# A change to a kernel

A Trainium2 kernel in raw Bass. Each change is traced through the code before it is run; then its result is given, and at the end why.

## The inputs

From the reference program:

~~~python
kernel_name = 'mk_prb_d1_jaxref_r8_2837e1'
~~~

The reference program's inputs, by name, type and shape:

~~~text
L0_attn_hidden_states: float32 [8, 512, 128]
L0_attn_Wq: float32 [128, 128]
L0_attn_bq: float32 [128]
L0_attn_Wk: float32 [128, 128]
L0_attn_bk: float32 [128]
L0_attn_Wv: float32 [128, 128]
L0_attn_bv: float32 [128]
L0_attn_Wo: float32 [128, 128]
L0_attn_bo: float32 [128]
L0_attn_Wpk: float32 [128, 128]
L0_attn_bpk: float32 [128]
L0_attn_Wpq: float32 [128, 128]
L0_attn_bpq: float32 [128]
L0_attn_rel_emb: float32 [64, 128]
L0_attn_ln_g: float32 [128]
L0_attn_ln_b: float32 [128]
L0_ffn_router_w: float32 [8, 128]
L0_ffn_w1_w: float32 [8, 512, 128]
L0_ffn_w1_b: float32 [8, 512]
L0_ffn_w2_w: float32 [8, 128, 512]
L0_ffn_w2_b: float32 [8, 128]
L0_ffn_wg_w: float32 [8, 512, 128]
L0_ffn_wg_b: float32 [8, 512]
~~~

## The kernel

This version passes the check below. Parts that the changes do not touch are left out, as marked.

~~~python
from contextlib import ExitStack
import numpy as np
import concourse.bass as bass
from concourse import mybir
F32 = mybir.dt.float32
BF16 = mybir.dt.bfloat16
ALU = mybir.AluOpType
ACT = mybir.ActivationFunctionType
AX = mybir.AxisListType.X
P = 128
B, S, H = 8, 512, 128
NH, HD = 16, 8
NT = S // P
SPAN = 32
NPOS = 2 * SPAN
E, F = 8, 512
NF = F // P
EPS = 1e-5
SCALE = 1.0 / float(np.sqrt(np.float32(HD * 3)))
SEQ_A = (0, 0, 1, 1, 0, 2)
SEQ_B = (0, 1, 0, 1, 2, 0)
KR = len(SEQ_A) * HD
REC_ROWS = KR + 3
REC_Q, REC_K63, REC_K0, REC_K = 0, 1, 2, 3
BLK = 64
BAND_HI = 57
BAND_LO = 64
# ... lines 28 to 36 stand in the diff
LAG = 3
def bucket_rows():
    rel = np.arange(-(S - 1), S)
    mid = SPAN // 2
    a = np.where((rel < mid) & (rel > -mid), mid - 1, np.abs(rel)).astype(np.float32)
    lg = np.ceil(np.log(a / np.float32(mid)) / np.float32(np.log((2 * SPAN - 1) / mid))
                 * np.float32(mid - 1)) + mid
    b = np.where(a <= mid, rel, lg * np.sign(rel)).astype(np.int32)
    return np.clip(b + SPAN, 0, NPOS - 1)
def constants():
    rows = bucket_rows()
    at = lambda delta: rows[delta + S - 1]
    assert all(at(d) == NPOS - 1 for d in range(BAND_HI + 1, S)) and all(at(-d) == 0 for d in range(BAND_LO, S))
    pick_k = np.zeros((NPOS, NB + 2), np.float32)
    pick_q = np.zeros((NPOS, NB + 2), np.float32)
    for t in range(NB):
        pick_k[at(BAND_HI - t), t] += 1
        pick_q[at(t - BAND_LO), t] += 1
    pick_k[NPOS - 1, :NB] -= 1
    pick_q[NPOS - 1, :NB] -= 1
    for m in (pick_k, pick_q):
        m[NPOS - 1, NB] = 1
        m[0, NB + 1] = 1
    headmask = (np.arange(H)[:, None] // HD == np.arange(NH)[None, :]).astype(np.float32)
    before = np.broadcast_to(np.tril(np.ones((E, E), np.float32), -1).reshape(1, E * E), (P, E * E))
    return {"ident": np.eye(P, dtype=np.float32), "pick_k": pick_k, "pick_q": pick_q,
            "headmask": headmask, "before": np.ascontiguousarray(before)}
def chain(eng, sem, base, total):
    count = [0]
    def step(ins, wait=True):
        count[0] += 1
        assert count[0] <= total
        ins.then_inc(sem, 1)
        if wait:
            eng.wait_ge(sem, base + count[0])
    return step
def wait_apart(eng, passed, *waits):
    for sem, value in waits:
        eng.wait_ge(sem, value)
    eng.sem_inc(passed, 1)
def build(nc, a):
    with ExitStack() as top:
        dram = lambda name, shape, dt=F32: nc.dram_tensor(name, shape, dt, kind="Internal").ap()
        scratch = {
            "rec": dram("rec", [B * NH, REC_ROWS, 4 * S], BF16),
            "tab": dram("tab", [NH, KR, 2 * NB], BF16),
# ... lines 83 to 89 stand in the diff
        sb_top = lambda name, shape, dt=F32: top.enter_context(nc.sbuf_tensor(name, shape, dt))
        ident = sb_top("ident_sb", [P, P])
        setup_and_project(nc, a, scratch, ident)
        experts(nc, a, scratch)
        attention(nc, scratch, ident)
        output(nc, a, scratch, ident)
def setup_and_project(nc, a, scratch, ident):
    rec, tab = scratch["rec"], scratch["tab"]
    with ExitStack() as ctx:
        sb = lambda name, shape, dt=F32: ctx.enter_context(nc.sbuf_tensor("a_" + name, shape, dt))
        psb = lambda name: ctx.enter_context(nc.psum_tensor("a_ps_" + name, [P, S], F32))
        sem = lambda name: ctx.enter_context(nc.semaphore("a_" + name))
# ... lines 102 to 106 left out
        before = sb("before", [P, E * E])
        headmask = sb("headmask", [P, NH])
        pick = {n: sb(n, [NPOS, NB + 2]) for n in ("pick_k", "pick_q")}
        rel = sb("rel", [NPOS, H])
        ones = sb("ones", [P, 3 * S], BF16)
        zeros = sb("zeros", [P, NT * PITCH])
# ... lines 113 to 130 left out
        far = sb("far", [2 * NH, S])
        farr = sb("farr", [2 * NH, S])
        farp = sb("farp", [2 * NH, 3, S], BF16)
        val = sb("val", [P, NH, NT, HD])
# ... lines 135 to 140 left out
        loaded, inited, xloaded, stored, ones_ready = (sem(n) for n in
                                                       ("loaded", "inited", "xloaded", "stored", "ones_ready"))
        dch, rstd_in, rstd_out, xn_ready = sem("dch"), sem("rstd_in"), sem("rstd_out"), sem("xn_ready")
        xnt_ps, xnt_ready, qk_ps, vl_ps, k_ready, far_ps, far_out = (sem(n) for n in (
            "xnt_ps", "xnt_ready", "qk_ps", "vl_ps", "k_ready", "far_ps", "far_out"))
        X_ready, high, rest, middle, low = (sem(n) for n in ("X_ready", "high", "rest", "middle", "low"))
        fhigh, frest, fmiddle, flow = (sem(n) for n in ("fhigh", "frest", "fmiddle", "flow"))
        val_ready, lg_ready, ex_ready, gt_ready, gt_ps, gts_ready = (sem(n) for n in (
            "val_ready", "lg_ready", "ex_ready", "gt_ready", "gt_ps", "gts_ready"))
        re_ready, ret_ps, ret_ready, pos_ps, pos_ready, tab_ps, tab_ready = (sem(n) for n in (
            "re_ready", "ret_ps", "ret_ready", "pos_ps", "pos_ready", "tab_ps", "tab_ready"))
        srstd_in, srstd_out, tables = sem("srstd_in"), sem("srstd_out"), sem("tables")
        sch, passed = sem("sch"), sem("passed")
        loads = [(ident[:, :], a["ident"]), (router[:, :], a["router_t"]), (before[:, :], a["before"]),
                 (headmask[:, :], a["headmask"]), (rel[:, :], a["rel_emb"])]
        loads += [(w[n][:, :], a[n]) for n in names]
        loads += [(bc[n][:, :], a[n]) for n in bc]
# ... lines 158 to 164 stand in the diff
        @block.sync
        def _(sp):
# ... lines 167 to 173 stand in the diff
            for o in (REC_Q, REC_K):
                sp.dma_start(rec[:, KR:REC_ROWS, o * S:(o + 1) * S],
                             ones[:, :].rearrange("p (r s) -> p r s", r=3)).then_inc(inited, 16)
            sp.wait_ge(tables, 5)
            for g in range(6):
                for o, seq in ((0, SEQ_B), (1, SEQ_A)):
                    sp.dma_start(tab.rearrange("h (g d) c -> g h d c", d=HD)[g, :, :, o * NB:(o + 1) * NB],
                                 tabp[:, seq[g], o, :]).then_inc(inited, 16)
            with sp.Fori(0, B) as b:
                sp.dma_start(x[:, :, :], a["x"][bass.ds(b, 1)].rearrange("o (t p) c -> p (o t) c", p=P)
                             ).then_inc(xloaded, 16)
                rec_b = rec[bass.ds(b * NH, NH)]
                sp.wait_ge(xnt_ready, b + 1)
                sp.dma_start(scratch["xnt"][bass.ds(b, 1)].rearrange("o p s -> (o p) s"), xnt[:, :]).then_inc(stored, 16)
                sp.wait_ge(val_ready, b + 1)
                sp.dma_start(scratch["val"][bass.ds(b, 1)].rearrange("o p c -> (o p) c"),
                             val[:, :, :, :].rearrange("p h t d -> p (h t d)")).then_inc(stored, 16)
                sp.wait_ge(gts_ready, b + 1)
                sp.dma_start(scratch["gate"][:, bass.ds(b * S, S)].rearrange("e (t k) -> t e k", t=NT),
                             gts[:, :]).then_inc(stored, 16)
                sp.wait_ge(flow, b + 1)
                for p in range(3):
                    for f in range(2):
                        sp.dma_start(rec_b[:, KR + p, (1 + f) * S:(2 + f) * S],
                                     farp[f * NH:(f + 1) * NH, p, :]).then_inc(stored, 16)
                wait_apart(sp, passed, (low, b + 1))
                for g in range(6):
                    rows = slice(g * HD, (g + 1) * HD)
                    sp.dma_start(rec_b[:, rows, 0:S], XP[:, SEQ_A[g], 0, :]).then_inc(stored, 16)
                    sp.dma_start(rec_b[:, rows, S:4 * S],
                                 XP[:, SEQ_B[g], 1:4, :].rearrange("p o s -> p (o s)")).then_inc(stored, 16)
                wait_apart(sp, passed, (stored, (b + 1) * (16 * STORES)))
            sp.wait_ge(inited, 16 * (n_init + n_tab))
        @block.gpsimd
        def _(pool):
# ... lines 209 to 218 left out
        def _(pe):
            pe.wait_ge(loaded, NLOAD)
            pe.wait_ge(re_ready, 1)
            nc.tensor.transpose(ps_x[:, 0:NPOS], re[:, :], ident[0:NPOS, 0:NPOS]).then_inc(ret_ps, 1)
# ... lines 223 to 227 left out
            nc.tensor.matmul(ps_l[:, 0:NB + 2], pos[:, 1, :], pick["pick_q"][:, :], start=True, stop=True).then_inc(tab_ps, 1)
            pe.wait_ge(tables, 5)
            with pe.Fori(0, B) as b:
                pe.wait_ge(xn_ready, b + 1)
                for t in range(NT):
                    last = nc.tensor.transpose(ps_x[:, t * P:(t + 1) * P], xn[:, t, :], ident[:, :])
                last.then_inc(xnt_ps, 1)
                pe.wait_ge(xnt_ready, b + 1)
                for t in range(NT):
                    tok = xnt[:, t * P:(t + 1) * P]
                    nc.tensor.matmul(ps_l[:, t * E:(t + 1) * E], tok, router[:, :], start=True, stop=True)
                    last = nc.tensor.matmul(ps_v[:, t * H:(t + 1) * H], tok, w["Wv"][:, :], start=True, stop=True)
                last.then_inc(vl_ps, 1)
# ... lines 241 to 246 left out
                nc.tensor.transpose(ps_g[0:NT * E, 0:P], gt[:, :, :].rearrange("p t e -> p (t e)"),
                                    ident[:, :]).then_inc(gt_ps, 1)
        @block.scalar
        def _(act):
            act.wait_ge(ret_ps, 1)
            nc.scalar.activation(ret[:, :], ps_x[:, 0:NPOS], ACT.Copy).then_inc(ret_ready, 1)
            act.wait_ge(tables, 5)
            with act.Fori(0, B) as b:
                act.wait_ge(xnt_ps, b + 1)
                nc.scalar.activation(xnt[:, :], ps_x[:, :], ACT.Copy).then_inc(xnt_ready, 1)
# ... lines 257 to 264 left out
                nc.scalar.activation(XP[:, 0], X[:, :, :], ACT.Copy).then_inc(high, 1)
                act.wait_ge(far_ps, b + 1)
                nc.scalar.activation(far[:, :], ps_w[0:2 * NH, :], ACT.Copy).then_inc(far_out, 1)
                act.wait_ge(far_out, b + 1)
                nc.scalar.activation(farp[:, 0, :], far[:, :], ACT.Copy).then_inc(fhigh, 1)
                act.wait_ge(rest, b + 1)
                nc.scalar.activation(XP[:, 1], XR[:, :, :], ACT.Copy).then_inc(middle, 1)
# ... lines 272 to 277 left out
        def _(dve):
# ... lines 279 to 312 left out
            with dve.Fori(0, B) as b:
# ... lines 314 to 322 left out
                for t in range(NT):
                    ins = nc.vector.tensor_scalar(xn[:, t, :], x[:, t, :], mv[:, t, 0:1], rs[:, t:t + 1],
# ... lines 325 to 342 left out
                flat = lambda m: m[:, :, :, :].rearrange("p t e f -> p t (e f)")
# ... lines 344 to 357 left out
def experts(nc, a, scratch):
    with ExitStack() as ctx:
        sb = lambda name, shape, dt=F32: ctx.enter_context(nc.sbuf_tensor("m_" + name, shape, dt))
        psb = lambda name: ctx.enter_context(nc.psum_tensor("m_ps_" + name, [P, S], F32))
        sem = lambda name: ctx.enter_context(nc.semaphore("m_" + name))
# ... lines 363 to 376 left out
        loaded, xloaded, ys = sem("loaded"), sem("xloaded"), sem("ys")
        zeroed, acc_set = sem("zeroed"), sem("acc_set")
        g_ready, u_ready, ge_ready, h_ready = sem("g_ready"), sem("u_ready"), sem("ge_ready"), sem("h_ready")
        part_ready, summed = sem("part_ready"), sem("summed")
        h_used, passed = sem("h_used"), sem("passed")
# ... lines 382 to 386 left out
        def _(sp):
            for dst, src in loads:
                sp.dma_start(dst, src).then_inc(loaded, 16)
            with sp.Fori(0, B) as b:
                sp.dma_start(xnt[:, :], scratch["xnt"][bass.ds(b, 1)].rearrange("o p s -> (o p) s")).then_inc(xloaded, 16)
# ... lines 392 to 394 left out
                sp.dma_start(scratch["yt"][bass.ds(b, 1)].rearrange("o p s -> (o p) s"), acc[:, :]).then_inc(ys, 16)
                wait_apart(sp, passed, (ys, (b + 1) * 16))
        @block.tensor
        def _(pe):
            pe.wait_ge(loaded, 16 * len(loads))
            with pe.Fori(0, B) as b:
                pe.wait_ge(xloaded, (b + 1) * 32)
                def up(k):
                    e, f = divmod(k, NF)
                    at = slice(f * P, (f + 1) * P)
                    if k >= 2:
                        pe.wait_ge(ge_ready, b * K + k - 1)
                    nc.tensor.matmul(ps_g[k % 2][:, :], wg[:, e, at], xnt[:, :], start=True, stop=True).then_inc(g_ready, 1)
                    if k >= 2:
                        pe.wait_ge(h_ready, b * K + k - 1)
                    nc.tensor.matmul(ps_u[k % 2][:, :], w1[:, e, at], xnt[:, :], start=True, stop=True).then_inc(u_ready, 1)
# ... lines 411 to 423 left out
        def _(act):
# ... lines 425 to 433 left out
        def _(dve):
# ... lines 435 to 454 left out
        def _(pool):
# ... lines 456 to 458 left out
            with pool.Fori(0, B) as b:
# ... lines 460 to 462 left out
                    pool.wait_ge(part_ready, b * E + e + 1)
                    nc.gpsimd.tensor_tensor(acc[:, :], acc[:, :], part[:, e % 2, :], ALU.add).then_inc(summed, 1)
                    pool.wait_ge(summed, b * E + e + 1)
                pool.wait_ge(ys, (b + 1) * 16)
def attention(nc, scratch, ident):
    rec, tab, skew = scratch["rec"], scratch["tab"], scratch["skew"]
    with ExitStack() as ctx:
# ... lines 470 to 485 stand in the diff
        cout = sb("cout", [P, NT, GH * HD])
# ... lines 487 to 496 stand in the diff
        pv_done, o_sb, o_t, c_ready = sem("pv_done"), sem("o_sb"), sem("o_t"), sem("c_ready")
        r_ready, passed = sem("r_ready"), sem("passed")
# ... lines 499 to 550 stand in the diff
            def store_ctx(g):
                b, hg = g // (NH // GH), g % (NH // GH)
# ... lines 553 to 636 stand in the diff
                                     start=False, stop=False, skip_group_check=True)
# ... lines 638 to 799 stand in the diff
        psb = lambda name: ctx.enter_context(nc.psum_tensor("d_ps_" + name, [P, S], F32))
        sem = lambda name: ctx.enter_context(nc.semaphore("d_" + name))
        wo = sb("wo", [P, H])
        cin = [sb(f"cin{i}", [P, NT, H]) for i in range(2)]
        yt = [sb(f"yt{i}", [P, S]) for i in range(2)]
        x = [sb(f"x{i}", [P, NT, H]) for i in range(2)]
        ct = sb("ct", [P, S])
        res = [sb(f"res{i}", [P, NT, H]) for i in range(2)]
        ps_c = [psb(f"c{i}") for i in range(2)]
        ps_r = [psb(f"r{i}") for i in range(2)]
        w_in, c_t, ct_ready, r_ready, res_ready = (sem(n) for n in ("w_in", "c_t", "ct_ready", "r_ready", "res_ready"))
        ins_ = [sem(f"in{i}") for i in range(2)]
        outs = [sem(f"out{i}") for i in range(2)]
# ... lines 813 to 815 left out
        def _(sp):
            sp.dma_start(wo[:, :], a["Wo"]).then_inc(w_in, 16)
            def load(b, i):
                one = bass.ds(b, 1)
# ... lines 820 to 822 left out
            def store(b, i):
                sp.wait_ge(res_ready, b + 1)
                sp.dma_start(a["out"][bass.ds(b, 1)].rearrange("o (t p) c -> p (o t) c", p=P), res[i][:, :, :]).then_inc(outs[i], 16)
# ... lines 826 to 835 left out
        def _(pe):
            pe.wait_ge(w_in, 16)
            with pe.Fori(0, N2) as u:
                for i in range(2):
                    pe.wait_ge(ins_[i], (u + 1) * 48)
                    for t in range(NT):
                        ins = nc.tensor.transpose(ps_c[i][:, t * P:(t + 1) * P], cin[i][:, t, :], ident[:, :])
                    ins.then_inc(c_t, 1)
                    pe.wait_ge(ct_ready, u * 2 + i + 1)
                    for t in range(NT):
                        at = slice(t * P, (t + 1) * P)
                        nc.tensor.matmul(ps_r[i][:, at], ct[:, at], wo[:, :], start=True, stop=False, skip_group_check=True)
                        ins = nc.tensor.matmul(ps_r[i][:, at], yt[i][:, at], ident[:, :], start=False, stop=True,
                                               is_transpose=True, skip_group_check=True)
                    ins.then_inc(r_ready, 1)
        @block.scalar
        def _(act):
            with act.Fori(0, N2) as u:
                for i in range(2):
                    act.wait_ge(c_t, u * 2 + i + 1)
                    nc.scalar.activation(ct[:, :], ps_c[i][:, :], ACT.Copy).then_inc(ct_ready, 1)
        @block.vector
        def _(dve):
            def add(b, i):
                dve.wait_ge(r_ready, b + 1)
# ... lines 861 to 868 left out
def kernel(**inputs):
# ... lines 870 to 874 left out
    rows = lambda v: np.broadcast_to(v.reshape(1, H), (P, H))
# ... lines 876 to 895 left out
~~~

## The check

Each version is built for the chip and then run in the instruction-level simulator with its race detector on. The run must end, and the outputs must be finite and agree with the reference within bounds. A version can fail by a data race, a semaphore race, a deadlock, NaN or inf, wrong values, a read of memory that it has not written, or a refusal by the build. The simulator fills memory that was never written with NaN and refuses most reads of bytes that still belong to an earlier tile.

## Change 1, to the kernel above

~~~diff
--- before.py
+++ after.py
@@ -28,9 +28,10 @@
 NB = BAND_HI + BAND_LO + 1
 TAIL = 2 * BLK - 1 - BAND_LO
 WROW = NB + TAIL
-PITCH = 256
+PITCH = 264
 WIN = 3 * BLK
 QOFF = BAND_LO - BAND_HI
+KSTART = QOFF + TAIL
 BW = S + 2 * BLK
 GH = 4
 NG = B * NH // GH
@@ -83,7 +84,7 @@
             "xnt": dram("xnt", [B, P, S]),
             "gate": dram("gate", [E, B * S]),
             "val": dram("val", [B, P, NH * NT * HD]),
-            "skew": dram("skew", [2, 2, NT * P * PITCH]),
+            "skew": dram("skew", [GH, 2, NT * P * PITCH]),
             "ctx": dram("ctx", [B, S, H]),
             "yt": dram("yt", [B, P, S]),
         }
@@ -158,7 +159,7 @@
         loads += [(col[n][:, :], a[n + "_col"]) for n in col]
         loads += [(pick[n][:, :], a[n]) for n in pick]
         NLOAD = 16 * len(loads)
-        n_init = 4 + 2
+        n_init = 2 * GH + 2
         n_tab = 2 * 6
         STORES = 12 + 6 + 1 + 1 + 1
         block = ctx.enter_context(nc.Block())
@@ -167,7 +168,7 @@
             for dst, src in loads:
                 sp.dma_start(dst, src).then_inc(loaded, 16)
             sp.wait_ge(ones_ready, 2)
-            for slot in range(2):
+            for slot in range(GH):
                 for term in range(2):
                     dst = scratch["skew"][slot, term].rearrange("(t p c) -> p t c", t=NT, p=P)
                     sp.dma_start(dst, zeros[:, :].rearrange("p (t c) -> p t c", t=NT)).then_inc(inited, 16)
@@ -470,16 +471,15 @@
         sb = lambda name, shape, dt=F32: ctx.enter_context(nc.sbuf_tensor("c_" + name, shape, dt))
         psb = lambda name: ctx.enter_context(nc.psum_tensor("c_ps_" + name, [P, S], F32))
         sem = lambda name: ctx.enter_context(nc.semaphore("c_" + name))
-        recs = [sb(f"rec{j}", [REC_ROWS, 4 * S], BF16) for j in range(GH)]
-        tabs = [sb(f"tab{j}", [KR, 2 * NB], BF16) for j in range(GH)]
-        cq = [sb(f"cq{j}", [P, NT, WROW]) for j in range(2)]
-        ck = [sb(f"ck{j}", [P, NT, WROW]) for j in range(2)]
-        pq = [sb(f"pq{j}", [P, NT, BW]) for j in range(2)]
-        pk = [sb(f"pk{j}", [P, NT, PITCH]) for j in range(2)]
+        recs = [sb(f"rec{i}", [REC_ROWS, GH, 4 * S], BF16) for i in range(2)]
+        tabs = [sb(f"tab{i}", [KR, GH, 2 * NB], BF16) for i in range(2)]
+        terms = [sb(f"terms{i}", [P, 2, NT, WROW]) for i in range(2)]
+        wide = [sb(f"wide{j}", [P, 2, NT, BW]) for j in range(GH)]
         prob = sb("prob", [P, 4, S])
-        probt = sb("probt", [P, GH, NT, S])
+        probt = [sb(f"probt{i}", [P, GH, NT, S]) for i in range(2)]
         low = sb("low", [P, 16])
-        rsum, rinv = sb("rsum", [P, GH, NT]), sb("rinv", [P, GH, NT])
+        rsum = sb("rsum", [P, GH, NT])
+        rinv = [sb(f"rinv{i}", [P, GH, NT]) for i in range(2)]
         vin = sb("vin", [P, GH * NT, HD])
         vz = sb("vz", [P, GH * NT, 32])
         osb = sb("osb", [P, S])
@@ -487,10 +487,10 @@
         ps_c, ps_o = psb("c"), psb("o")
         ps_s = [psb(f"s{i}") for i in range(4)]
         ps_t = [psb(f"t{i}") for i in range(2)]
-        rec_in = [sem(f"rec_in{j}") for j in range(GH)]
-        skew_out = [sem(f"skew_out{j}") for j in range(2)]
-        skew_in = [sem(f"skew_in{j}") for j in range(2)]
-        cleared, v_in, v_ready, ctx_out = sem("cleared"), sem("v_in"), sem("v_ready"), sem("ctx_out")
+        rec_in = [sem(f"rec_in{i}") for i in range(2)]
+        skew_out = [sem(f"skew_out{j}") for j in range(GH)]
+        skew_in = [sem(f"skew_in{j}") for j in range(GH)]
+        cleared, corners, v_in, v_ready, ctx_out = (sem(n) for n in ("cleared", "corners", "v_in", "v_ready", "ctx_out"))
         cq_ps, ck_ps, cq_sb, ck_sb, tails = sem("cq_ps"), sem("ck_ps"), sem("cq_sb"), sem("ck_sb"), sem("tails")
         s_ready, m_ready, p_ready, t_ready = sem("s_ready"), sem("m_ready"), sem("p_ready"), sem("t_ready")
         evac = {"dve": sem("evac_dve"), "act": sem("evac_act")}
@@ -499,52 +499,65 @@
         TILES = GH * NT
         on_dve = [t for t in range(TILES) if t % NT == 1]
         on_act = [t for t in range(TILES) if t not in on_dve]
+        PV_AT = (2, 4, 6, 8)
+        OUT_AT, FLIP_AT, NORM_AT = 9, 11, 12
         def evacuated(eng, g, t):
             who, mine = ("dve", on_dve) if t in on_dve else ("act", on_act)
             eng.wait_ge(evac[who], g * len(mine) + mine.index(t) + 1)
-        def head(t):
-            return t // NT
-        def previous(g, t, back):
-            return (g, t - back) if t >= back else (g - 1, t - back + TILES)
+        def after(G):
+            return G[0] + 1, 1 - G[1]
+        def before(G):
+            return G[0] - 1, 1 - G[1]
+        def back(G, t, by):
+            return (G, t - by) if t >= by else (before(G), t - by + TILES)
+        def ahead(G, j, by):
+            return (G, j + by) if j + by < GH else (after(G), j + by - GH)
+        def groups(eng, run):
+            run((0, 0), True, False)
+            with eng.Fori(0, NG // 2 - 1) as u:
+                run((u * 2 + 1, 1), False, False)
+                run((u * 2 + 2, 0), False, False)
+            run((NG - 1, 1), False, True)
         block = ctx.enter_context(nc.Block())
-        def ahead(g, j, by):
-            return (g, j + by) if j + by < GH else (g + 1, j + by - GH)
-        def groups(eng, run):
-            run(0, True, False)
-            with eng.Fori(1, NG - 1) as g:
-                run(g, False, False)
-            run(NG - 1, False, True)
         @block.sync
         def _(sp):
-            def load_rec(g, j):
-                n = g * GH + j
-                sp.dma_start(recs[j][:, 0:3 * S], rec[bass.ds(n, 1), :, 0:3 * S].rearrange("o r c -> (o r) c")).then_inc(rec_in[j], 16)
-                sp.dma_start(recs[j][0:KR, 3 * S:4 * S], rec[bass.ds(n, 1), 0:KR, 3 * S:4 * S].rearrange("o r c -> (o r) c")
-                             ).then_inc(rec_in[j], 16)
-                hg = n % NH
-                sp.dma_start(tabs[j][:, :], tab[bass.ds(hg, 1)].rearrange("o r c -> (o r) c")).then_inc(rec_in[j], 16)
-            def write_skew(g, j):
-                slot = j % 2
-                sp.wait_ge(tails, (g * GH + j + 1) * 2)
-                for term, (src, off) in enumerate(((cq[slot], QOFF), (ck[slot], 1))):
-                    for half in range(2):
-                        flat = skew[slot, term]
-                        dst = bass.AP(flat.tensor, flat.offset + half * BLK * PITCH + off,
-                                      [[PITCH + 1, BLK], [P * PITCH, NT], [1, WROW]])
-                        sp.dma_start(dst, src[half * BLK:(half + 1) * BLK, :, :]).then_inc(skew_out[slot], 16)
-            def read_skew(g, j):
-                slot = j % 2
-                wait_apart(sp, passed, (skew_out[slot], (g * 2 + j // 2 + 1) * 64))
+            def load_rec(G):
+                g, side = G
+                mine = rec[bass.ds(g * GH, GH)].rearrange("h r c -> r h c")
+                into = recs[side]
+                hg = g % (NH // GH)
+                sp.dma_start(tabs[side][:, :, :], tab[bass.ds(hg * GH, GH)].rearrange("h r c -> r h c")).then_inc(rec_in[side], 16)
+                sp.dma_start(into[:, :, 0:S], mine[:, :, 0:S]).then_inc(rec_in[side], 16)
+                sp.dma_start(into[0:KR, :, 3 * S:4 * S], mine[0:KR, :, 3 * S:4 * S]).then_inc(rec_in[side], 16)
+                sp.dma_start(into[:, :, S:3 * S], mine[:, :, S:3 * S]).then_inc(rec_in[side], 16)
+            def write_skew(G, j, fresh=False):
+                g = G[0]
+                wait_apart(sp, passed, (tails, (g * GH + j + 1) * 2))
+                if not fresh:
+                    sp.wait_ge(skew_in[j], g * 64)
                 for half in range(2):
+                    flat = skew[j, 0]
+                    dst = bass.AP(flat.tensor, flat.offset + half * BLK * PITCH + QOFF,
+                                  [[PITCH + 1, BLK], [P * PITCH, 2 * NT], [1, WROW]])
                     rows = slice(half * BLK, (half + 1) * BLK)
-                    src = skew[slot, 0].rearrange("(t p c) -> p t c", t=NT, p=P)[rows, :, 0:WIN]
-                    whole = pq[slot][rows, :, :]
-                    dst = bass.AP(whole.tensor, whole.offset + half * BLK,
-                                  [list(whole.ap[0]), [BW + P, NT], [1, WIN]])
-                    sp.dma_start(dst, src).then_inc(skew_in[slot], 16)
-                    src = skew[slot, 1].rearrange("(t p c) -> p t c", t=NT, p=P)[rows, :, BLK:BLK + WIN]
-                    sp.dma_start(pk[slot][rows, :, half * BLK:half * BLK + WIN], src).then_inc(skew_in[slot], 16)
-            def load_v(g):
+                    sp.dma_start(dst, terms[j % 2][rows, :, :, :].rearrange("p a t c -> p (a t) c")).then_inc(skew_out[j], 16)
+            def read_skew(G, j, fresh=False):
+                g = G[0]
+                if not fresh:
+                    wait_apart(sp, passed, (s_ready, (g - 1) * TILES + (j + 1) * NT))
+                    wait_apart(sp, passed, (m_ready, (g - 1) * TILES + (j + 1) * NT))
+                wait_apart(sp, passed, (skew_out[j], (g + 1) * 32))
+                for half in range(2):
+                    for term in range(2):
+                        flat = skew[j, term]
+                        src = bass.AP(flat.tensor, flat.offset + half * BLK * PITCH + term * KSTART,
+                                      [[PITCH, BLK], [P * PITCH, NT], [1, WIN]])
+                        whole = wide[j][half * BLK:(half + 1) * BLK, term, :, :]
+                        dst = bass.AP(whole.tensor, whole.offset + half * BLK,
+                                      [list(whole.ap[0]), [BW + P, NT], [1, WIN]])
+                        sp.dma_start(dst, src).then_inc(skew_in[j], 16)
+            def load_v(G):
+                g = G[0]
                 b, hg = g // (NH // GH), g % (NH // GH)
                 sp.dma_start(vin[:, :, :], scratch["val"][bass.ds(b, 1), :, bass.ds(hg * (GH * NT * HD), GH * NT * HD)]
                              .rearrange("o p (c d) -> (o p) c d", d=HD)).then_inc(v_in, 16)
@@ -553,84 +566,95 @@
                 dst = scratch["ctx"][bass.ds(b, 1), :, bass.ds(hg * (GH * HD), GH * HD)]
                 sp.wait_ge(c_ready, g + 1)
                 sp.dma_start(dst.rearrange("o (t p) c -> p (o t) c", p=P), cout[:, :, :]).then_inc(ctx_out, 16)
-            for j in range(GH):
-                load_rec(0, j)
-            load_v(0)
-            write_skew(0, 0)
-            write_skew(0, 1)
-            sp.wait_ge(cleared, 4)
-            read_skew(0, 0)
-            read_skew(0, 1)
-            sp.wait_ge(skew_in[0], 64)
-            write_skew(0, 2)
-            def run(g, first, last):
+            load_rec((0, 0))
+            for j in range(3):
+                write_skew((0, 0), j, True)
+            sp.wait_ge(corners, GH)
+            for j in range(2):
+                sp.wait_ge(cleared, j + 1)
+                read_skew((0, 0), j, True)
+            def run(G, first, last):
+                g = G[0]
+                if not last:
+                    if not first:
+                        wait_apart(sp, passed, (s_ready, g * TILES))
+                    load_rec(after(G))
                 for j in range(GH):
                     if not last or j + 2 < GH:
-                        sp.wait_ge(s_ready, g * TILES + (j + 1) * NT)
-                        sp.wait_ge(m_ready, g * TILES + (j + 1) * NT)
-                        read_skew(*ahead(g, j, 2))
-                    if not last:
-                        load_rec(g + 1, j)
-                    if j == 1 and not first:
+                        if first and j < 2:
+                            sp.wait_ge(cleared, j + 3)
+                        read_skew(*ahead(G, j, 2), fresh=first and j < 2)
+                    if not last or j + 3 < GH:
+                        write_skew(*ahead(G, j, 3), fresh=first and j == 0)
+                    if j == 1:
+                        if not first:
+                            wait_apart(sp, passed, (v_ready, g + 1))
+                        load_v(G)
+                    if j == 3 and not first:
                         store_ctx(g - 1)
-                    if j == 2 and not last:
-                        wait_apart(sp, passed, (v_ready, g + 2))
-                        load_v(g + 1)
-                    if not last or j + 3 < GH:
-                        g3, j3 = ahead(g, j, 3)
-                        wait_apart(sp, passed, (skew_in[j3 % 2], (g3 * 2 + j3 // 2) * 64))
-                        write_skew(g3, j3)
             groups(sp, run)
             store_ctx(NG - 1)
             sp.wait_ge(ctx_out, 16 * NG)
         @block.gpsimd
         def _(pool):
+            for m in wide:
+                for i in range(NT):
+                    nc.gpsimd.memset(m[:, 1, i, i * P:i * P + BLK], 0.0)
+                    ins = nc.gpsimd.memset(m[:, 1, i, i * P + WIN:i * P + WIN + BLK], 0.0)
+                ins.then_inc(corners, 1)
             nc.gpsimd.memset(vz[:, :, :], 0.0).then_inc(v_ready, 1)
             pool.wait_ge(v_ready, 1)
-            def tail(g, j):
-                n = g * GH + j
-                slot = j % 2
+            def tail(G, j):
+                n = G[0] * GH + j
+                m = terms[j % 2]
                 wait_apart(pool, passed, (cq_sb, n + 1))
-                nc.gpsimd.tensor_copy(cq[slot][:, :, NB:WROW], cq[slot][:, :, NB - 1:NB].to_broadcast([P, NT, TAIL])).then_inc(tails, 1)
+                nc.gpsimd.tensor_copy(m[:, 0, :, NB:WROW], m[:, 0, :, NB - 1:NB].to_broadcast([P, NT, TAIL])).then_inc(tails, 1)
                 wait_apart(pool, passed, (ck_sb, n + 1))
-                nc.gpsimd.tensor_copy(ck[slot][:, :, 0:TAIL], ck[slot][:, :, TAIL:TAIL + 1].to_broadcast([P, NT, TAIL])).then_inc(tails, 1)
+                nc.gpsimd.tensor_copy(m[:, 1, :, 0:TAIL], m[:, 1, :, TAIL:TAIL + 1].to_broadcast([P, NT, TAIL])).then_inc(tails, 1)
             for j in range(3):
-                tail(0, j)
-            def run(g, first, last):
-                wait_apart(pool, passed, (v_in, (g + 1) * 16), *([] if first else [(pv_done, g)]))
-                nc.gpsimd.tensor_copy(vz[:, :, 0:HD], vin[:, :, :]).then_inc(v_ready, 1)
+                tail((0, 0), j)
+            def run(G, first, last):
+                g = G[0]
                 for j in range(GH):
+                    if j == 3:
+                        wait_apart(pool, passed, (v_in, (g + 1) * 16), *([] if first else [(pv_done, g)]))
+                        nc.gpsimd.tensor_copy(vz[:, :, 0:HD], vin[:, :, :]).then_inc(v_ready, 1)
                     if not last or j + 3 < GH:
-                        tail(*ahead(g, j, 3))
+                        tail(*ahead(G, j, 3))
             groups(pool, run)
         @block.tensor
         def _(pe):
-            def content_terms(g, j, first_ever=False):
+            def content_terms(G, j, first_ever=False):
+                g, side = G
                 if not first_ever:
                     pe.wait_ge(ck_sb, g * GH + j)
-                pe.wait_ge(rec_in[j], (g + 1) * 48)
+                if j == 0:
+                    pe.wait_ge(rec_in[side], (g - side) * 32 + 64)
                 for i in range(NT):
-                    last = nc.tensor.matmul(ps_c[:, i * NB:(i + 1) * NB], recs[j][0:KR, i * P:(i + 1) * P],
-                                            tabs[j][:, 0:NB], start=True, stop=True)
+                    last = nc.tensor.matmul(ps_c[:, i * NB:(i + 1) * NB], recs[side][0:KR, j, i * P:(i + 1) * P],
+                                            tabs[side][:, j, 0:NB], start=True, stop=True)
                 last.then_inc(cq_ps, 1)
-            def key_terms(g, j):
+            def key_terms(G, j):
+                g, side = G
                 pe.wait_ge(cq_sb, g * GH + j + 1)
                 for i in range(NT):
-                    last = nc.tensor.matmul(ps_c[:, i * NB:(i + 1) * NB], recs[j][0:KR, 3 * S + i * P:3 * S + (i + 1) * P],
-                                            tabs[j][:, NB:2 * NB], start=True, stop=True)
+                    last = nc.tensor.matmul(ps_c[:, i * NB:(i + 1) * NB], recs[side][0:KR, j, 3 * S + i * P:3 * S + (i + 1) * P],
+                                            tabs[side][:, j, NB:2 * NB], start=True, stop=True)
                 last.then_inc(ck_ps, 1)
-            def scores(g, t, reuse):
+            def scores(G, t, reuse):
                 j, i = divmod(t, NT)
-                r, k = recs[j], pk[j % 2]
+                g, side = G
+                r, k = recs[side][:, j, :], wide[j]
                 if reuse:
-                    gp, tp = previous(g, t, 4)
+                    (gp, _), tp = back(G, t, 4)
                     pe.wait_ge(p_ready, gp * TILES + tp + 1)
                 if i == 0:
-                    pe.wait_ge(skew_in[j % 2], (g * 2 + j // 2 + 1) * 64)
+                    pe.wait_ge(skew_in[j], (g + 1) * 64)
                 out = ps_s[t % 4]
                 q = r[:, i * P:(i + 1) * P]
                 edge = (i + 1) * P
                 far = edge + BLK
+                at = BLK + i * P
                 nc.tensor.matmul(out[:, 0:edge], q, r[:, S:S + edge], start=True, stop=False, skip_group_check=True)
                 if i < NT - 1:
                     nc.tensor.matmul(out[0:BLK, edge:far], q[:, 0:BLK], r[:, 2 * S + edge:2 * S + far],
@@ -638,162 +662,181 @@
                     nc.tensor.matmul(out[BLK:P, edge:far], q[:, BLK:P], r[:, S + edge:S + far],
                                      start=False, stop=False, skip_group_check=True)
                     nc.tensor.matmul(out[:, far:S], q, r[:, 2 * S + far:3 * S], start=False, stop=False, skip_group_check=True)
-                    nc.tensor.matmul(out[BLK:P, edge:far], k[:, i + 1, 0:BLK], ident[:, 0:BLK],
+                    nc.tensor.matmul(out[BLK:P, edge:far], k[:, 1, i + 1, at + BLK:at + P], ident[:, 0:BLK],
                                      start=False, stop=False, skip_group_check=True)
                 if i > 0:
-                    nc.tensor.matmul(out[0:BLK, i * P - BLK:i * P], k[:, i - 1, PITCH - BLK:PITCH],
+                    nc.tensor.matmul(out[0:BLK, i * P - BLK:i * P], k[:, 1, i - 1, at:at + BLK],
                                      ident[:, BLK:P], start=False, stop=False, skip_group_check=True)
-                nc.tensor.matmul(out[:, i * P:edge], k[:, i, BLK:BLK + P], ident[:, :], is_transpose=True,
+                nc.tensor.matmul(out[:, i * P:edge], k[:, 1, i, at:at + P], ident[:, :], is_transpose=True,
                                  start=False, stop=True, skip_group_check=True).then_inc(s_ready, 1)
-            def transposes(g, t, reuse):
+            def transposes(G, t, reuse):
                 if reuse:
-                    gp, tp = previous(g, t, 2)
+                    (gp, _), tp = back(G, t, 2)
                     evacuated(pe, gp, tp)
-                pe.wait_ge(p_ready, g * TILES + t + 1)
+                pe.wait_ge(p_ready, G[0] * TILES + t + 1)
                 for kt in range(NT):
                     last = nc.tensor.transpose(ps_t[t % 2][:, kt * P:(kt + 1) * P], prob[:, t % 4, kt * P:(kt + 1) * P], ident[:, :])
                 last.then_inc(t_ready, 1)
+            def weigh_values(G, kt):
+                g, side = G
+                if kt == 0:
+                    pe.wait_ge(v_ready, g + 2)
+                    if not (isinstance(g, int) and g == 0):
+                        pe.wait_ge(c_ready, g)
+                    evacuated(pe, g, on_dve[-1])
+                    evacuated(pe, g, on_act[-1])
+                for j in range(GH):
+                    out = nc.tensor.matmul(ps_o[32 * j:32 * j + 32, :], vz[:, j * NT + kt, :], probt[side][:, j, kt, :],
+                                           start=kt == 0, stop=kt == NT - 1, tile_position=(0, 32 * j))
+                if kt == NT - 1:
+                    out.then_inc(pv_done, 1)
+            def flip_sums(g):
+                pe.wait_ge(o_sb, g + 1)
+                for i in range(NT):
+                    ins = nc.tensor.transpose(ps_o[:, i * P:(i + 1) * P], osb[:, i * P:(i + 1) * P], ident[:, :])
+                ins.then_inc(o_t, 1)
             for j in range(3):
-                content_terms(0, j, j == 0)
-                key_terms(0, j)
+                content_terms((0, 0), j, j == 0)
+                key_terms((0, 0), j)
             for t in range(LAG):
-                scores(0, t, False)
-            def run(g, first, last):
+                scores((0, 0), t, False)
+            def run(G, first, last):
                 for t in range(TILES):
                     j, i = divmod(t, NT)
                     if i == 0 and (not last or j + 3 < GH):
-                        content_terms(*ahead(g, j, 3))
+                        content_terms(*ahead(G, j, 3))
                     if i == 2 and (not last or j + 3 < GH):
-                        key_terms(*ahead(g, j, 3))
+                        key_terms(*ahead(G, j, 3))
                     if t + LAG < TILES:
-                        scores(g, t + LAG, not (first and t + LAG < 4))
+                        scores(G, t + LAG, not (first and t + LAG < 4))
                     elif not last:
-                        scores(g + 1, t + LAG - TILES, True)
-                    transposes(g, t, not (first and t < 2))
-                    if t == 1 and not first:
-                        pe.wait_ge(o_sb, g)
-                        flip_sums()
-                pe.wait_ge(v_ready, g + 2)
-                if not first:
-                    pe.wait_ge(c_ready, g)
-                evacuated(pe, g, on_dve[-1])
-                evacuated(pe, g, on_act[-1])
-                for kt in range(NT):
-                    for j in range(GH):
-                        out = nc.tensor.matmul(ps_o[32 * j:32 * j + 32, :], vz[:, j * NT + kt, :], probt[:, j, kt, :],
-                                               start=kt == 0, stop=kt == NT - 1, tile_position=(0, 32 * j))
-                out.then_inc(pv_done, 1)
-            def flip_sums():
-                for i in range(NT):
-                    ins = nc.tensor.transpose(ps_o[:, i * P:(i + 1) * P], osb[:, i * P:(i + 1) * P], ident[:, :])
-                ins.then_inc(o_t, 1)
+                        scores(after(G), t + LAG - TILES, True)
+                    transposes(G, t, not (first and t < 2))
+                    if not first:
+                        if t in PV_AT:
+                            weigh_values(before(G), PV_AT.index(t))
+                        if t == FLIP_AT:
+                            flip_sums(G[0] - 1)
             groups(pe, run)
-            pe.wait_ge(o_sb, NG)
-            flip_sums()
+            for kt in range(NT):
+                weigh_values((NG - 1, 1), kt)
+            flip_sums(NG - 1)
         @block.vector
         def _(dve):
-            for m in (*pq, *pk):
-                nc.vector.memset(m[:, :, :], 0.0).then_inc(cleared, 1)
-            def take_content(g, j, fresh=False):
-                slot = j % 2
-                dve.wait_ge(cq_ps, g * GH + j + 1)
+            for m in wide:
+                nc.vector.memset(m[:, 0, :, :], 0.0).then_inc(cleared, 1)
+            def written_out(G, j):
+                (g, _), jp = (G, j - 2) if j >= 2 else (before(G), j + 2)
+                dve.wait_ge(skew_out[jp], (g + 1) * 32)
+            def take_content(G, j, fresh=False):
+                dve.wait_ge(cq_ps, G[0] * GH + j + 1)
                 if not fresh:
-                    dve.wait_ge(skew_out[slot], (g * 2 + j // 2) * 64)
-                nc.vector.tensor_copy(cq[slot][:, :, 0:NB], ps_c[:, 0:NT * NB].rearrange("p (t c) -> p t c", c=NB)).then_inc(cq_sb, 1)
-            def take_key(g, j, fresh=False):
-                slot = j % 2
-                dve.wait_ge(ck_ps, g * GH + j + 1)
+                    written_out(G, j)
+                nc.vector.tensor_copy(terms[j % 2][:, 0, :, 0:NB], ps_c[:, 0:NT * NB].rearrange("p (t c) -> p t c", c=NB)).then_inc(cq_sb, 1)
+            def take_key(G, j, fresh=False):
+                dve.wait_ge(ck_ps, G[0] * GH + j + 1)
                 if not fresh:
-                    dve.wait_ge(skew_out[slot], (g * 2 + j // 2) * 64)
-                nc.vector.tensor_copy(ck[slot][:, :, TAIL:WROW], ps_c[:, 0:NT * NB].rearrange("p (t c) -> p t c", c=NB)).then_inc(ck_sb, 1)
-            def lowest(g, t):
+                    written_out(G, j)
+                nc.vector.tensor_copy(terms[j % 2][:, 1, :, TAIL:WROW], ps_c[:, 0:NT * NB].rearrange("p (t c) -> p t c", c=NB)).then_inc(ck_sb, 1)
+            def lowest(G, t):
                 j, i = divmod(t, NT)
+                g = G[0]
                 waits = [(s_ready, g * TILES + t + 1)]
                 if i == 0:
-                    waits.append((skew_in[j % 2], (g * 2 + j // 2 + 1) * 64))
+                    waits.append((skew_in[j], (g + 1) * 64))
                 wait_apart(dve, passed, *waits)
                 s = ps_s[t % 4][:, :]
-                nc.vector.tensor_tensor_reduce(out=s, in0=s, in1=pq[j % 2][:, i, BLK:BLK + S], scale=-SCALE, scalar=3.0e38,
+                nc.vector.tensor_tensor_reduce(out=s, in0=s, in1=wide[j][:, 0, i, BLK:BLK + S], scale=-SCALE, scalar=3.0e38,
                                                op0=ALU.add, op1=ALU.min, accum_out=low[:, t:t + 1]).then_inc(m_ready, 1)
-            def take_transposes(g, t):
+            def take_transposes(G, t):
+                g, side = G
                 dve.wait_ge(t_ready, g * TILES + t + 1)
                 j, i = divmod(t, NT)
-                nc.vector.tensor_copy(probt[:, j, :, i * P:(i + 1) * P], ps_t[t % 2][:, :].rearrange("p (k q) -> p k q", k=NT)
+                nc.vector.tensor_copy(probt[side][:, j, :, i * P:(i + 1) * P], ps_t[t % 2][:, :].rearrange("p (k q) -> p k q", k=NT)
                                       ).then_inc(evac["dve"], 1)
-            def invert(g, j):
+            def invert(G, j):
+                g, side = G
                 dve.wait_ge(p_ready, g * TILES + (j + 1) * NT)
-                nc.vector.reciprocal(rinv[:, j, :], rsum[:, j, :]).then_inc(r_ready, 1)
-            def normalise(g):
+                nc.vector.reciprocal(rinv[side][:, j, :], rsum[:, j, :]).then_inc(r_ready, 1)
+            def normalise(G):
+                g, side = G
                 dve.wait_ge(o_t, g + 1)
                 dve.wait_ge(r_ready, (g + 1) * GH)
                 if not (isinstance(g, int) and g == 0):
                     dve.wait_ge(ctx_out, g * 16)
                 nc.vector.tensor_tensor(cout[:, :, :].rearrange("p t (j d) -> p t j d", j=GH),
                                         ps_o[:, :].rearrange("p (t j d) -> p t j d", t=NT, j=GH)[:, :, :, 0:HD],
-                                        rinv[:, :, :].rearrange("p j t -> p t j").unsqueeze(3).to_broadcast([P, NT, GH, HD]),
+                                        rinv[side][:, :, :].rearrange("p j t -> p t j").unsqueeze(3).to_broadcast([P, NT, GH, HD]),
                                         ALU.mult).then_inc(c_ready, 1)
             for j in range(3):
-                take_content(0, j, j < 2)
-                take_key(0, j, j < 2)
+                take_content((0, 0), j, j < 2)
+                take_key((0, 0), j, j < 2)
             for t in range(LAG):
-                lowest(0, t)
-            def run(g, first, last):
+                lowest((0, 0), t)
+            def run(G, first, last):
+                g = G[0]
                 for t in range(TILES):
                     j, i = divmod(t, NT)
                     if i == 0 and (not last or j + 3 < GH):
-                        take_content(*ahead(g, j, 3))
+                        take_content(*ahead(G, j, 3))
                     if i == 2 and (not last or j + 3 < GH):
-                        take_key(*ahead(g, j, 3))
+                        take_key(*ahead(G, j, 3))
                     if t + LAG < TILES:
-                        lowest(g, t + LAG)
+                        lowest(G, t + LAG)
                     elif not last:
-                        lowest(g + 1, t + LAG - TILES)
+                        lowest(after(G), t + LAG - TILES)
                     if t in on_dve:
-                        if first is False and t == on_dve[0]:
-                            dve.wait_ge(pv_done, g)
-                        take_transposes(g, t)
+                        if not first and t == on_dve[0]:
+                            if not (isinstance(g, int) and g == 1):
+                                dve.wait_ge(pv_done, g - 1)
+                        take_transposes(G, t)
                     if i == 0:
                         if j == 1 and not first:
-                            dve.wait_ge(c_ready, g)
+                            dve.wait_ge(c_ready, g - 1)
                         if j > 0:
-                            invert(g, j - 1)
+                            invert(G, j - 1)
                         elif not first:
-                            invert(g - 1, GH - 1)
-                    if t == 2 and not first:
-                        normalise(g - 1)
+                            invert(before(G), GH - 1)
+                    if t == NORM_AT and not first:
+                        normalise(before(G))
             groups(dve, run)
-            invert(NG - 1, GH - 1)
-            normalise(NG - 1)
+            invert((NG - 1, 1), GH - 1)
+            normalise((NG - 1, 1))
         @block.scalar
         def _(act):
-            def exponentiate(g, t, reuse):
+            def exponentiate(G, t, reuse):
                 j, i = divmod(t, NT)
-                act.wait_ge(m_ready, g * TILES + t + 1)
+                act.wait_ge(m_ready, G[0] * TILES + t + 1)
                 if reuse:
-                    gp, tp = previous(g, t, 4)
+                    (gp, _), tp = back(G, t, 4)
                     act.wait_ge(t_ready, gp * TILES + tp + 1)
                 nc.scalar.activation(prob[:, t % 4, :], ps_s[t % 4][:, :], ACT.Exp, bias=low[:, t:t + 1], scale=-1.0,
                                      accum_out=rsum[:, j, i:i + 1]).then_inc(p_ready, 1)
             for t in range(LAG):
-                exponentiate(0, t, False)
-            def run(g, first, last):
+                exponentiate((0, 0), t, False)
+            def take_sums(g):
+                act.wait_ge(pv_done, g + 1)
+                if not (isinstance(g, int) and g == 0):
+                    act.wait_ge(o_t, g)
+                nc.scalar.activation(osb[:, :], ps_o[:, :], ACT.Copy).then_inc(o_sb, 1)
+            def run(G, first, last):
+                g, side = G
                 for t in range(TILES):
                     j, i = divmod(t, NT)
                     if t + LAG < TILES:
-                        exponentiate(g, t + LAG, not (first and t + LAG < 4))
+                        exponentiate(G, t + LAG, not (first and t + LAG < 4))
                     elif not last:
-                        exponentiate(g + 1, t + LAG - TILES, True)
+                        exponentiate(after(G), t + LAG - TILES, True)
                     if t in on_act:
                         act.wait_ge(t_ready, g * TILES + t + 1)
                         if not first and t == on_act[0]:
-                            act.wait_ge(pv_done, g)
-                        nc.scalar.activation(probt[:, j, :, i * P:(i + 1) * P],
+                            act.wait_ge(pv_done, g - 1)
+                        nc.scalar.activation(probt[side][:, j, :, i * P:(i + 1) * P],
                                              ps_t[t % 2][:, :].rearrange("p (k q) -> p k q", k=NT), ACT.Copy).then_inc(evac["act"], 1)
-                act.wait_ge(pv_done, g + 1)
-                if not first:
-                    act.wait_ge(o_t, g)
-                nc.scalar.activation(osb[:, :], ps_o[:, :], ACT.Copy).then_inc(o_sb, 1)
+                    if t == OUT_AT and not first:
+                        take_sums(g - 1)
             groups(act, run)
+            take_sums(NG - 1)
 def output(nc, a, scratch, ident):
     with ExitStack() as ctx:
         sb = lambda name, shape, dt=F32: ctx.enter_context(nc.sbuf_tensor("d_" + name, shape, dt))
~~~

### Trace

1. Hunks in order.
- `PITCH` 256 to 264; new `KSTART = QOFF + TAIL`.
- `skew` gets GH=4 slots; `n_init` becomes 10; the zero loop runs over 4 slots.
- `recs`, `tabs`, `probt`, `rinv` are doubled by side; `cq/ck` merge into `terms[2]`, `pq/pk` into `wide[4]`.
- Semaphores: `rec_in[2]`, `skew_out[4]`, `skew_in[4]`, new `corners`.
- `groups` is unrolled by two with G=(g, side); constants `PV_AT`, `OUT_AT`, `FLIP_AT`, `NORM_AT`.
- SP: grouped `load_rec`, merged `write_skew`, new `read_skew` windows, moved `load_v`/`store_ctx`.
- Pool: corner memsets, `vz` copy moved to j==3.
- PE: `weigh_values` moves into the next group; `flip_sums`, already there at t=1, moves to t=11.
- DVE: clears term 0 only, `written_out`, later `normalise`, `c_ready` wait lowered to g-1.
- ACT: `take_sums` at t=9, `pv_done` wait lowered to g-1.

2. Constants. NB=122, TAIL=63, WROW=185, QOFF=7, KSTART=70, BW=640, NG=32, TILES=16. The loop runs u=0..14, covering g=1..30; g=31 has side 1. Init DMAs: 4·2+2=10, equal to `n_init`.

3. SBUF bytes per partition in `attention`.
- `recs` 2·4·2048·2 = 32768; `tabs` 2·4·244·2 = 3904; `terms` 2·2·4·185·4 = 11840.
- `wide` 4·2·4·640·4 = 81920; `prob` 8192; `probt` 2·4·4·512·4 = 65536.
- `low` 64, `rsum` 64, `rinv` 128, `vin` 512, `vz` 2048, `osb` 2048, `cout` 512, `ident` 512.
- Running sum: 32768, 36672, 48512, 130432, 138624, 204160, plus 5888 gives 210048.
The Trainium skill page "SBUF — State Buffer" gives about 208 KiB usable. The margin is about 2,800 bytes, so it fits. PSUM stays at 1+1+4+2 = 8 banks.

4. Skew geometry. Row p of a half is written at p·265+7 within the half, that is column 7+p to 191+p; the largest is 254 < 264, so no row spills. The merged dim `[P * PITCH, 2 * NT]` steps into term 1, whose offset is NT·P·PITCH; correct. The key term was written at offset 1 and read from 64, a shift of 63; now 7 and 70, again 63. The read ends at 70+192 = 262 ≤ 264. Unwritten cells are zeros from setup.

5. `wide` windows. Tile i starts at column i·128+half·64 of its row; the last end is 384+64+192 = 640, inside BW. Old column c of `pk[:, i]` is now `i·P + c`. With `at = 64+128i`: `at+BLK:at+P` of tile i+1 is (i+1)·128+0..64, matching the old `0:BLK`; `at:at+BLK` of tile i-1 is (i-1)·128+192..256, matching the old tail; `at:at+P` matches `BLK:BLK+P`. Bytes not loaded are half 1 at 0..64 and half 0 at 192..256, both covered by the pool memsets. The two memsets of a tile are disjoint. `sp.wait_ge(corners, GH)` precedes the first `read_skew`. `corners` sits on only the last of eight memsets per buffer; each core runs its queue in order on its own partitions.

6. DMA counts. `rec_in[side]`: 4 DMAs = 64 per load; g=0 waits 64, g=1 waits 64, g=2 waits 128, g=31 waits 30·32+64 = 1024 = 16 loads. `load_rec(after(G))` waits `s_ready ≥ g·16`, after all scores of g-1, and PE has by then passed the earlier `rec_in` wait. `skew_out[j]`: 2 DMAs, 32 per group; `skew_in[j]`: 4 DMAs, 64 per group. A new write waits `skew_in[j] ≥ g·64`; a new read waits `s_ready` and `m_ready` of the previous group's head. `written_out((0,0),2)` waits `skew_out[0] ≥ 32`; for (g,0) it waits `skew_out[2] ≥ g·32`. Both match the last DMA reading that `terms` slot.

7. Progress. PE at g=0,t=0 needs `ck_sb ≥ 3`, met in the prologue. `take_content((0,3))` needs `skew_out[1] ≥ 32`, issued in the SP prologue. `weigh_values(g-1, 0)` at t=2 needs `v_ready ≥ g+1`: pool copies at j==3 of run g-1 after `pv_done ≥ g-1` (PE t=8 of run g-1) and `v_in` from SP j==1. It needs `c_ready ≥ g-1`, from `normalise` at t=12 of run g-1. SP `store_ctx(g-1)` waits `c_ready ≥ g`, DVE t=12 of run g; PE needs nothing later from SP before t=13, and `read_skew` for (g+1,0) comes at j==2. No cycle appears.

8. `vz`, `vin`, `ps_o`, `osb`. `load_v(g)` waits `v_ready ≥ g+1`, the copy of g-1. `take_sums` waits `pv_done` and `o_t`; `flip_sums` waits `o_sb`; `normalise` waits `o_t`; the next `weigh_values` waits `c_ready`. The chain on bank `ps_o` is closed. `probt[side]` is rewritten after `pv_done ≥ g-1`, the reads of g-2; at g=1 ACT waits for 0, which is met at once.

9. `rinv[side]`. `invert(G,0)` at t=4 follows `c_ready ≥ g-1`, the `normalise` of g-2 on the same side. `invert(before(G),3)` at t=0 writes the side last read by `normalise(g-3)`, covered by the wait `c_ready ≥ g-2` in run g-1. `r_ready ≥ (g+1)·4` orders the read.

10. `rsum` is still single. Is the read by `invert` ordered before the next group's `accum_out=rsum[:, j, i:i + 1]`? ACT waits `m_ready`, incremented by a later DVE instruction. For j=0: invert at t=4, rewrite by ACT at t=13 after `lowest` issued at DVE t=13. For j=3: invert(g-1,3) at t=0 of run g, rewrite by tile 12, at ACT t=9, after `lowest(G,12)` issued at DVE t=9. The Trainium skill page "PSUM — Partial Sum Buffer" states the VectorE queue is strict FIFO, which is issue order, so explicit waits are checked too. In the old code DVE itself waited `r_ready ≥ g·4` at t=2, before `lowest(g,12)` at t=9, covering invert(g-1,3) explicitly. Now `normalise` sits at t=12, so that wait comes after `lowest(G,12)` is issued.

11. Explicit cover for each invert. invert(g,0) at t=4 is increment 4g+1; the DVE waits `r_ready ≥ 4g` in run g, both old and new, and the rewrite of `rsum[:,0,0]` comes at t=13 of run g. So the old code too left invert(g,0) covered only by a later DVE instruction's increment: ACT waits on `m_ready` from an instruction nine tiles behind the reciprocal on the same engine. Other routes: none through `r_ready`. The j=3 case now has that same form, with many DVE instructions between, including ones held on `t_ready` and `s_ready`. The hazard is a read retiring before a much later instruction of the same FIFO completes; it is the weakest ordering here, but not a shown fault.

12. `low` and `terms`. `low[:, t]` is rewritten 16 tiles later, after `s_ready`, which follows `p_ready` of tile t-4 and so later ACT work. The pool tails write `terms` after `cq_sb`/`ck_sb`, which follow `written_out`. `tails ≥ (n+1)·2` before `write_skew` covers all four writers. DVE clears term 0 and pool term 1 of `wide`, disjoint bytes; `cleared ≥ j+1` precedes each fresh read.

13. Weighing. Space fits by under 3 KiB, counts agree, indices map onto the old ones. The riskiest new access is the rewrite of `rsum[:, 3, :]` after `invert(before(G), GH - 1)`, closed by `act.wait_ge(m_ready, G[0] * TILES + t + 1)` on later DVE work. Second risk is the build on space or on loop register expressions. The forecast is a pass.

Verdict before the run: it passes the check (chance of passing: 66 in 100).

### Result

The version passed the check.

## Why change 1 passed

A near version failed with a data race:

~~~text
RaceCondition: Serialization hazard (Pool instruction with Q7 core 0 writing SBUF partitions 64-79 then Pool instruction with Q7 core 4 writing SBUF partitions 64-79): the earlier instruction is Pool instruction #130 and engine Pool is only synchronized with Pool instructions through #98 when the current instruction issues; two Q7 cores both reading, or both writing, the same 16 SBUF partitions at the same time can corrupt data and hang the Pool engine (seen on trn2 hardware). Make the Pool engine wait for the earlier instruction's completion before it issues the current one.
Earlier instruction:
[cut]
~~~

From that version to this one:

~~~diff
--- before.py
+++ after.py
@@ -533,5 +533,5 @@
             def write_skew(G, j, fresh=False):
                 g = G[0]
-                sp.wait_ge(tails, (g * GH + j + 1) * 2)
+                wait_apart(sp, passed, (tails, (g * GH + j + 1) * 2))
                 if not fresh:
                     sp.wait_ge(skew_in[j], g * 64)
@@ -545,6 +545,6 @@
                 g = G[0]
                 if not fresh:
-                    sp.wait_ge(s_ready, (g - 1) * TILES + (j + 1) * NT)
-                    sp.wait_ge(m_ready, (g - 1) * TILES + (j + 1) * NT)
+                    wait_apart(sp, passed, (s_ready, (g - 1) * TILES + (j + 1) * NT))
+                    wait_apart(sp, passed, (m_ready, (g - 1) * TILES + (j + 1) * NT))
                 wait_apart(sp, passed, (skew_out[j], (g + 1) * 32))
                 for half in range(2):
@@ -578,5 +578,5 @@
                 if not last:
                     if not first:
-                        sp.wait_ge(s_ready, g * TILES)
+                        wait_apart(sp, passed, (s_ready, g * TILES))
                     load_rec(after(G))
                 for j in range(GH):
@@ -600,8 +600,6 @@
             for m in wide:
                 for i in range(NT):
-                    a = m[0:BLK, 1, i, i * P + WIN:i * P + WIN + BLK]
-                    z = m[BLK:P, 1, i, i * P:i * P + BLK]
-                    nc.gpsimd.memset(a, 0.0)
-                    ins = nc.gpsimd.memset(z, 0.0)
+                    nc.gpsimd.memset(m[:, 1, i, i * P:i * P + BLK], 0.0)
+                    ins = nc.gpsimd.memset(m[:, 1, i, i * P + WIN:i * P + WIN + BLK], 0.0)
                 ins.then_inc(corners, 1)
             nc.gpsimd.memset(vz[:, :, :], 0.0).then_inc(v_ready, 1)
~~~

The fragile place is the new Pool corner memsets on `wide`, followed with no wait by `nc.gpsimd.memset(vz[:, :, :], 0.0)`. The rule comes from the message: two Q7 cores must not write the same 16 partitions without a wait between them, and cores are counted from the operand's start partition.

In the near version `z = m[BLK:P, 1, i, i * P:i * P + BLK]` starts at partition 64, so core 0 writes partitions 64-79. The `vz` memset starts at 0, so core 4 writes 64-79. The pair is likely the last `z` memset and the `vz` memset: #130 lies 32 instructions after #98, and the loop issues 4·4·2 = 32 memsets.

This version writes `m[:, 1, i, i * P:i * P + BLK]` and its partner over all 128 partitions. Every Pool operand in `attention` then starts at 0, so each partition keeps one core. Before the change, no corner memsets preceded the `vz` memset.

The wider memsets also zero bytes that `read_skew` later fills. `sp.wait_ge(corners, GH)` orders those writes before the first `read_skew`. Behaviour on the chip: not run.

The trace in hindsight. Step 5 decided it: "each core runs its queue in order on its own partitions" holds, but only because every memset starts at partition 0, a condition the step never stated or tested. Step 13 ranked the `rsum` rewrite as riskiest and left the corner memsets out. Step 4's "zeros from setup" rested on left-out lines that fill `zeros`. The pass settles the build doubts (210048 bytes per partition, loop expressions) and shows the checker accepts the `rsum` ordering of steps 10 and 11. It settles nothing about the chip.

To carry over. When a change adds Pool instructions with no wait between them, check each operand's start partition. A slice starting at 64 next to a full-height write puts two Q7 cores on the same 16 partitions, even in different tensors.
